# A change to a kernel

A Trainium2 kernel in raw Bass. Each change is traced through the code before it is run; then its result is given, and at the end why.

## The inputs

From the reference program:

~~~python
kernel_name = 'mk_flamingo_gated_d1_seqx_r8_68a506'
~~~

The reference program's inputs, by name, type and shape:

~~~text
x: float32 [8, 128, 256]
ctx_2048: float32 [8, 128, 256]
mask_Bx1x2048_fk1: float32 [8, 1, 256]
g_xattn: float32 [1]
g_ffn: float32 [1]
L0_xattn_Wq: float32 [128, 128]
L0_xattn_bq: float32 [128]
L0_xattn_Wk: float32 [128, 128]
L0_xattn_bk: float32 [128]
L0_xattn_Wv: float32 [128, 128]
L0_xattn_bv: float32 [128]
L0_ffn_W1: float32 [1024, 256]
L0_ffn_W2: float32 [256, 1024]
~~~

## The kernel

This version passes the check below. Parts that the changes do not touch are left out, as marked.

~~~python
from contextlib import ExitStack
import concourse.bass as bass
from concourse import mybir
F32 = mybir.dt.float32
BF16 = mybir.dt.bfloat16
F16 = mybir.dt.float16
ALU = mybir.AluOpType
ACT = mybir.ActivationFunctionType
AX_X = mybir.AxisListType.X
HD = 8
PARTS = 3
NEG = 1000000.0
EPS = 1e-5
ROUND = 1536.0
def gated_block(nc, x, ctx_in, mask, g_xattn, g_ffn, Wq, bq, Wk, bk, Wv, bv, W1, W2, out):
    B, C, T = x.shape
    H = C // HD
    FF = W1.shape[0]
    PAIRS = B // 2
    HP = H // 2
    SLOTS = B * HP
    QUADS = SLOTS // 2
    AHEAD = 13
    SPLIT_ROWS = PARTS * PARTS * HD
    MASK_ROW = SPLIT_ROWS
    SHIFT_ROW = 96
    K_MAX = SHIFT_ROW
    K_EXP = SHIFT_ROW + PARTS
    FC = FF // 128
    DC = T // 128
    RING = 4
    WN = float(FF * T)
    with ExitStack() as ctx:
        def sb(name, shape, dt):
            return ctx.enter_context(nc.sbuf_tensor(name, shape, dt))
        def psum(name, shape, dt):
            return ctx.enter_context(nc.psum_tensor(name, shape, dt))
        def sem(name):
            return ctx.enter_context(nc.semaphore(name))
        ps_exp = psum("ps_exp", [128, 2, 1024], F32)
        ps_max = psum("ps_max", [128, 2, 512], F32)
        ps_pv = psum("ps_pv", [128, 512], F32)
        ps_mix = psum("ps_mix", [128, 512], F32)
        x_sb = sb("x_sb", [128, B, T], F32)
# ... lines 45 to 47 left out
        mask_s = sb("mask_s", [128, B, DC], F32)
# ... lines 49 to 54 left out
        tg = sb("tg", [128, 2], F32)
        ident = sb("ident", [128, 128], F32)
        ident16 = sb("ident16", [128, 128], F16)
# ... lines 58 to 60 left out
        q_st = sb("q_st", [128, PAIRS, H, 2 * T], BF16)
# ... lines 62 to 65 left out
        V_LEN = 2 * DC * H * 16
        v_aug = sb("v_aug", [128, 2, V_LEN + 16], F32)
        probs = sb("probs", [128, RING, 1024], F32)
# ... lines 69 to 89 left out
        w_q = [q_st[:, 3, 4 * w:4 * w + 4, :].rearrange("p h t -> p (h t)").bitcast(F16) for w in range(2)]
        wsum = sb("wsum", [128, 2], F32)
        wmean = sb("wmean", [128, 2], F32)
        wscale = sb("wscale", [128, 2], F32)
        w1T = sb("w1T", [128, DC, FF], BF16)
        w2T = sb("w2T", [128, FC, T], BF16)
        h_big = [probs[:, 0:FF // 1024, :].rearrange("p a b -> p (a b)"), probs[:, 2:2 + FF // 1024, :].rearrange("p a b -> p (a b)")]
        hq = q_st[:, 0, 0:4, :].rearrange("p h t -> p (h t)").bitcast(F16).rearrange("p (i f) -> p i f", i=2)
        hT = q_st[:, 0, 4:8, :].rearrange("p h t -> p (h t)").rearrange("p (i f) -> p i f", i=2)
        y = gain
        yq = q_st[:, 0, FC, 0:T].bitcast(F16)
        yT = k_st[:, 0, 0:B, 0:T]
        sc = sb("sc", [128, B, 6], F32)
        mv2 = sb("mv2", [128, 2], F32)
        rstd2 = sb("rstd2", [128, 1], F32)
        hs = sb("hs", [128, B, 4], F32)
        ps_turn = [ps_exp[:, 0, 0:512], ps_exp[:, 0, 512:1024], ps_exp[:, 1, 0:512], ps_exp[:, 1, 512:1024]]
        stats2 = sb("stats2", [128, 6], F32)
        names = """ld_x ld_x1 ld_x_rest ld_mask_rest first_ready ld_c0 ld_c1 ld_mask ld_mflat ld_wq ld_wk ld_wv ld_bias ld_gates ld_w1 ld_w2
            consts parts_split parts_out mrow_in pad_in pad_more pad_last
            wT_ready weights_T mask_turned mask_s_ready ln_stats rstd_ready xn_ready mix_ready
            qk_ready qk_hi qk_res qk_mid qk_lo v_raw v_ready tg_ready
            max_scores max_done shift_neg shift_hi shift_split shift_in exp_scores exp_done pv_done pv_copied
            att_ready x2_ready dve pool stored w_sum w_tot w_scaled w_rounded w_quant w_trans w_copied
            ln2_stats rstd2_ready y_deq yq_ready yT_ready h_psum h_ready hq_ready hT_psum hT_ready
            o_psum o_ready""".split()
        S = {n: sem(n) for n in names}
        ld_stack = [sem(f"stack_in{p}") for p in range(PAIRS)]
        ld_low = [sem(f"stack_low_in{p}") for p in range(2)]
        ld_mask_rows = [sem(f"mask_rows_in{p}") for p in range(PAIRS)]
        STACK_DMAS = 2 * PARTS * PARTS
        FFN_AT = SLOTS + 3
        LAST = FFN_AT + B + 2
        SECOND_TURN = 2 - AHEAD
        PAIR_EVENTS = {"stats": -34, "xn": -33, "q": -32, "k": -30, "mid": -28, "v": 2 - AHEAD}
        ENTRY_EVENTS = {"shift": HP - AHEAD, "sel": HP + 2, "y_stats": HP + 4, "y_quant": HP + 6, "y_turn": HP + 7}
        def events(slot):
            use = [(w, p) for p in range(2, PAIRS) for w, at in PAIR_EVENTS.items() if slot == 2 * HP * p + at]
            return use + [(w, b) for b in range(B) for w, at in ENTRY_EVENTS.items() if slot == HP * b + at]
        MIX_USERS = ("q", "k", "v", "shift", "sel", "y_turn")
        mix_order = []
        for s in range(-AHEAD, LAST):
            mix_order += [u for u in events(s) if u[0] in MIX_USERS]
        mix_at = {u: n for n, u in enumerate(mix_order)}
        first_at = {("q", 0): ps_mix[:], ("k", 0): ps_pv[:], ("q", 1): ps_max[:, 0, :], ("k", 1): ps_max[:, 1, :],
                    ("v", 0): ps_turn[1], ("v", 1): ps_turn[2]}
        FIRST_ORDER = [("q", 0), ("k", 0), ("v", 0), ("q", 1), ("k", 1), ("v", 1)]
        def projected(eng, what, p):
            if p < 2:
                eng.wait_ge(S["first_ready"], FIRST_ORDER.index((what, p)) + 1)
                return first_at[(what, p)]
            eng.wait_ge(S["mix_ready"], mix_at[(what, p)] + 1)
            return ps_mix[:]
        mask_parts = nc.dram_tensor("mask_parts", (2 * PARTS, B * T), BF16, kind="Internal").ap()
        block = ctx.enter_context(nc.Block())
        def q_at(b, h):
            return q_st[:, b // 2, h, (b % 2) * T:(b % 2 + 1) * T]
        def k_at(b, h):
            return k_st[:, b // 2, h, (b % 2) * T:(b % 2 + 1) * T]
        def hw_dmas(p):
            return STACK_DMAS - (PARTS if p < 2 else 0)
        def qk_p(p):
            return qk_p1 if p == 1 else qk_pm
        def load_ctx(eng, p):
            eng.dma_start(c_sb[:, p % 2, :].rearrange("c (b t) -> c b t", b=2),
                          ctx_in[2 * p:2 * p + 2].rearrange("b c t -> c b t")).then_inc(S[f"ld_c{p % 2}"], 16)
        @block.sync
        def _(sp):
            sp.dma_start(mflat[:, 0, :], mask.rearrange("b o (c s) -> (b o c) s", s=128)).then_inc(S["ld_mflat"], 16)
            sp.dma_start(x_sb[:, 0:2, :], x[0:2].rearrange("b c t -> c b t")).then_inc(S["ld_x"], 16)
            sp.dma_start(wqkv[:, 0, :], Wq).then_inc(S["ld_wq"], 16)
            load_ctx(sp, 0)
            sp.dma_start(wqkv[:, 1, :], Wk).then_inc(S["ld_wk"], 16)
            def load_mask(b0, b1, done):
                sp.dma_start(mask_b[:, b0:b1, :].rearrange("p b t -> p (b t)"),
                             mask[b0:b1].rearrange("b o t -> o (b t)").to_broadcast([128, (b1 - b0) * T])).then_inc(done, 16)
            load_mask(0, 4, S["ld_mask"])
            sp.dma_start(wqkv[:, 2, :], Wv).then_inc(S["ld_wv"], 16)
            def padding(p0, p1, done):
                n = (p1 - p0) * H * 2
                for st, lo, hi, tile in ((q_st, MASK_ROW + 9, SHIFT_ROW, zero_t), (k_st, MASK_ROW + 9, SHIFT_ROW, zero_t),
                                         (k_st, SHIFT_ROW, K_EXP, one_t)):
                    sp.dma_start(st[lo:hi, p0:p1, :, :].rearrange("r p h (b t) -> r (p h b) t", b=2),
                                 tile[0:hi - lo, :].unsqueeze(1).to_broadcast([hi - lo, n, T])).then_inc(done, 16)
            def last_padding():
                for st, lo, hi in ((q_st, MASK_ROW + 9, SHIFT_ROW), (k_st, MASK_ROW + 9, K_EXP)):
                    sp.dma_start(st[lo:hi, PAIRS - 1, :, :], st[lo:hi, 1, :, :]).then_inc(S["pad_last"], 16)
            def build_stack(p):
                for part, ready in enumerate(("qk_hi", "qk_mid", "qk_lo")):
                    for o, st in ((0, q_st), (1, k_st)):
                        if o and part == 2 and p < 2:
                            continue
                        sp.wait_ge(S[ready], 2 * p + o + 1)
                        for other in range(PARTS):
                            c = PARTS * other + part if o else PARTS * part + other
                            sp.dma_start(st[HD * c:HD * (c + 1), p, :, :], qk_p(p)[:, o, part, :]).then_inc(ld_stack[p], 16)
            def shift_rows(b):
                for part in range(PARTS):
                    if part == 0:
                        sp.wait_ge(S["shift_hi"], b + 1)
                    if part == 1:
                        sp.wait_ge(S["shift_split"], b + 1)
                    dst = q_st[SHIFT_ROW + part:SHIFT_ROW + part + 1, b // 2, :, (b % 2) * T:(b % 2 + 1) * T]
                    sp.dma_start(dst, negm_p[:, part, :]).then_inc(S["shift_in"], 16)
# ... lines 194 to 229 left out
            def link(ins):
                n[0] += 1
                ins.then_inc(S["pool"], 1)
                pool.wait_ge(S["pool"], n[0])
# ... lines 234 to 241 left out
            def inverse_std(var, r, minus, done):
                link(nc.gpsimd.tensor_scalar(r, var, EPS, None, ALU.add))
                nc.gpsimd.tensor_tensor(r, r, minus, ALU.pow).then_inc(done, 1)
            def pair_std(p):
                pool.wait_ge(S["ln_stats"], p + 1)
                inverse_std(mv[:, :, 1], rstd[:], minus_half[:], S["rstd_ready"])
# ... lines 248 to 262 left out
            def mask_rows(p):
                for o, st in ((0, q_st), (1, k_st)):
                    src = mrow[:, o, p * 2 * T:(p + 1) * 2 * T].unsqueeze(1)
                    pool.dma_start(st[MASK_ROW:MASK_ROW + 9, p, :, :],
                                   src.to_broadcast([9, H, 2 * T])).then_inc(ld_mask_rows[p], 16)
            def low_stack(p):
                pool.wait_ge(S["qk_lo"], 2 * p + 2)
                for other in range(PARTS):
                    c = PARTS * other + 2
                    pool.dma_start(k_st[HD * c:HD * (c + 1), p, :, :], qk_p(p)[:, 1, 2, :]).then_inc(ld_low[p], 16)
            def low_parts(p):
                for o in range(2):
                    pool.wait_ge(S["qk_mid"], 2 * p + o + 1)
                    nc.gpsimd.tensor_tensor(qk_pm[:, o, 2, :], qk[:, o, :], qk_pm[:, o, 1, :], ALU.subtract).then_inc(S["qk_lo"], 1)
            def residue(p):
                for o in range(2):
                    pool.wait_ge(S["qk_hi"], 2 * p + o + 1)
                    nc.gpsimd.tensor_tensor(qk[:, o, :], qk[:, o, :], qk_pm[:, o, 0, :], ALU.subtract).then_inc(S["qk_res"], 1)
            def mask_v(p):
                pool.wait_ge(S["v_raw"], p + 1)
                if p == 0:
                    pool.wait_ge(S["mask_s_ready"], 1)
                v = v_aug[:, p % 2, 0:V_LEN].rearrange("s (i n) -> s i n", i=2 * DC)
                v = v.rearrange("s i (h d) -> s i h d", h=H)
                m = mask_s[:, 2 * p:2 * p + 2, :].rearrange("s b c -> s (b c)").unsqueeze(2).unsqueeze(3)
                v = v[:, :, :, 0:HD]
                nc.gpsimd.tensor_tensor(v, v, m.to_broadcast([128, 2 * DC, H, HD]), ALU.mult).then_inc(S["v_ready"], 1)
# ... lines 290 to 300 left out
            def shift_low(b):
                pool.wait_ge(S["shift_hi"], b + 1)
                link(nc.gpsimd.tensor_tensor(negm[:], negm[:], negm_p[:, 0, :], ALU.subtract))
                link(nc.gpsimd.tensor_copy(negm_p[:, 1, :], negm[:]))
                nc.gpsimd.tensor_tensor(negm_p[:, 2, :], negm[:], negm_p[:, 1, :], ALU.subtract).then_inc(S["shift_split"], 1)
# ... lines 306 to 328 left out
        def _(act):
# ... lines 330 to 337 left out
            def high_parts(p):
                if p == 2:
                    act.wait_ge(ld_stack[0], 16 * hw_dmas(0))
                    act.wait_ge(ld_low[0], 16 * PARTS)
                if p == 3:
                    act.wait_ge(ld_stack[2], 16 * hw_dmas(2))
                for o in range(2):
                    act.wait_ge(S["qk_ready"], 2 * p + o + 1)
                    nc.scalar.activation(qk_p(p)[:, o, 0, :], qk[:, o, :], ACT.Copy).then_inc(S["qk_hi"], 1)
            def middle_parts(p):
                for o in range(2):
                    act.wait_ge(S["qk_res"], 2 * p + o + 1)
                    nc.scalar.activation(qk_p(p)[:, o, 1, :], qk[:, o, :], ACT.Copy).then_inc(S["qk_mid"], 1)
            high_parts(0)
            middle_parts(0)
            for w in range(2):
                act.wait_ge(S["ld_w2"] if w else S["ld_w1"], 16)
                if w:
                    act.wait_ge(S["w_sum"], 1)
                nc.scalar.activation(junk, w_nat[w], ACT.Abs, accum_out=wsum[:, w:w + 1]).then_inc(S["w_sum"], 1)
            def round_weights(w):
                act.wait_ge(S["w_scaled"], w + 1)
                nc.scalar.activation(w_q[w], w_nat[w], ACT.Copy, bias=ROUND,
                                     scale=wscale[:, w:w + 1]).then_inc(S["w_rounded"], 1)
            round_weights(0)
            high_parts(1)
            middle_parts(1)
            round_weights(1)
            for w in range(2):
                act.wait_ge(S["w_trans"], w + 1)
                for half in range(2):
                    src = ps_exp[:, w, half * 512:(half + 1) * 512].bitcast(F16)
                    if w == 0:
                        dst = w1T[:, :, :].rearrange("d k (c p) -> d c k p", c=FC)[:, 4 * half:4 * half + 4]
                        src = src.rearrange("d (c k p) -> d c k p", c=4, k=DC)
                    else:
                        dst = w2T[:, 4 * half:4 * half + 4, :]
                        src = src.rearrange("f (c d) -> f c d", c=4)
                    nc.scalar.activation(dst, src, ACT.Copy, bias=-ROUND).then_inc(S["w_copied"], 1)
            def silu(b):
                act.wait_ge(S["h_psum"], b + 1)
                act.wait_ge(S["y_deq"], b + 1)
                if b >= 2:
                    act.wait_ge(S["hq_ready"], b - 1)
                nc.scalar.activation(h_big[b % 2], ps_exp[:, b % 2, :], ACT.Silu,
                                     scale=sc[:, b, 3:4]).then_inc(S["h_ready"], 1)
            def h_turned(b):
                act.wait_ge(S["hT_psum"], b + 1)
                if b >= 2:
                    act.wait_ge(S["o_psum"], b - 1)
                nc.scalar.activation(hT[:, b % 2, :], ps_max[:, b % 2, :].bitcast(F16), ACT.Copy,
                                     bias=-ROUND).then_inc(S["hT_ready"], 1)
            for s in range(-AHEAD, LAST):
                if 0 <= s < SLOTS:
                    act.wait_ge(S["exp_scores"], s + 1)
                    if s == 0:
                        act.wait_ge(S["w_sum"], 2)
                    if s == 2:
                        act.wait_ge(ld_stack[1], 16 * hw_dmas(1))
                        act.wait_ge(ld_low[1], 16 * PARTS)
                    if s >= RING:
                        act.wait_ge(S["pv_done"], (s - RING) // 2 + 1)
                    nc.scalar.activation(probs[:, s % RING, :], ps_exp[:, s % 2, :], ACT.Exp).then_inc(S["exp_done"], 1)
                if s % 2 and 3 <= s < SLOTS + 2:
                    q = (s - 3) // 2
                    act.wait_ge(S["pv_done"], q + 1)
                    if q == 0:
                        act.wait_ge(S["pad_more"], 48)
                    if q >= 4 and q % 4 == 0:
                        act.wait_ge(S["mix_ready"], mix_at[("sel", q // 4 - 1)] + 1)
                    nc.scalar.activation(pv_sb[:, q % 4, :], ps_pv[:, 0:T], ACT.Copy).then_inc(S["pv_copied"], 1)
                for what, i in events(s):
                    if what == "k":
                        high_parts(i)
                    if what == "mid":
                        middle_parts(i)
                    if what == "y_turn":
                        act.wait_ge(S["mix_ready"], mix_at[("y_turn", i)] + 1)
                        nc.scalar.activation(yT[:, i, :], ps_mix[:, 0:T // 2].bitcast(F16), ACT.Copy,
                                             bias=-ROUND).then_inc(S["yT_ready"], 1)
                t = s - FFN_AT
                if 0 <= t < B:
                    silu(t)
                if 1 <= t < B + 1:
                    h_turned(t - 1)
        @block.vector
        def _(dve):
            n = [0]
            def link(ins):
                n[0] += 1
                ins.then_inc(S["dve"], 1)
                dve.wait_ge(S["dve"], n[0])
            def pair_stats(p):
                dve.wait_ge(S["ld_x_rest"] if p >= 2 else S["ld_x1"] if p else S["ld_x"], 16)
                for i in range(2):
                    link(nc.vector.bn_stats(stats[:, i, :], x_sb[:, 2 * p + i, :]))
                link(nc.vector.bn_aggr(mv[:, 0, :], stats[:, 0, :]))
                nc.vector.bn_aggr(mv[:, 1, :], stats[:, 1, :]).then_inc(S["ln_stats"], 1)
            def pair_normalise(p):
                dve.wait_ge(S["rstd_ready"], p + 1)
                if p:
                    projected(dve, "q", p - 1)
                for i in range(2):
                    nc.vector.tensor_scalar(xn[:, i * T:(i + 1) * T], x_sb[:, 2 * p + i, :], mv[:, i, 0:1],
                                            rstd[:, i:i + 1], ALU.subtract, ALU.mult).then_inc(S["xn_ready"], 1)
            def evac_qk(what, p):
                o = "qk".index(what)
                src = projected(dve, what, p)
                if o == 0 and p in (0, 2):
                    dve.wait_ge(S["ld_mask_rest"] if p else S["ld_mask"], 16)
                if p >= 1:
                    dve.wait_ge(S["qk_lo"], 2 * p + o - 1)
                b = bq_s[:] if o == 0 else bias2[:, 1:2]
                nc.vector.scalar_tensor_tensor(out=qk[:, o, :], in0=src, scalar=b,
                                               in1=mask_b[:, 2 * p:2 * p + 2, :].rearrange("p b t -> p (b t)"),
                                               op0=ALU.add, op1=ALU.mult).then_inc(S["qk_ready"], 1)
            def evac_v(p):
                src = projected(dve, "v", p)
                if p >= 2:
                    dve.wait_ge(S["pv_done"], H // 4 * 2 * (p - 1))
                out_v = v_aug[:, p % 2, 0:V_LEN].rearrange("s (i h d) -> s i h d", i=2 * DC, h=H)[:, :, :, 0:HD]
                in_v = src.rearrange("s (i h d) -> s i h d", i=2 * DC, h=H)
                bias = bv_b[:].rearrange("s (i h d) -> s i h d", i=1, h=H).to_broadcast([128, 2 * DC, H, HD])
                nc.vector.tensor_tensor(out_v, in_v, bias, ALU.add).then_inc(S["v_raw"], 1)
            dve.wait_ge(S["ld_mflat"], 16)
            link(nc.vector.tensor_scalar(mneg[:, 1, :], mflat[:, 0, :], -NEG, NEG, ALU.mult, ALU.add))
# ... lines 464 to 470 left out
            link(nc.vector.tensor_scalar(bq_s[:], bias2[:, 0:1], HD ** -0.5, None, ALU.mult))
            def turn_projection(o):
                dve.wait_ge(S["wT_ready"], o + 1)
                src = ps_turn[o][:, 0:128]
                dst = wT[:, o, :]
                if o < 2:
                    src = src.rearrange("c (h d) -> c d h", d=HD)
                    dst = dst.rearrange("c (d h) -> c d h", d=HD)
                nc.vector.tensor_scalar(dst, src, HD ** -0.5 if o == 0 else 1.0, None, ALU.mult).then_inc(S["weights_T"], 1)
            def split(p, step):
                for o in range(2):
                    dve.wait_ge(S["qk_mid" if step == 2 else "qk_hi"], 2 * p + o + 1)
                    dst = qk_p(p)[:, o, 2, :] if step == 2 else qk[:, o, :]
                    nc.vector.tensor_tensor(dst, qk[:, o, :], qk_p(p)[:, o, step - 1, :],
                                            ALU.subtract).then_inc(S["qk_lo" if step == 2 else "qk_res"], 1)
            def weight_scales():
                dve.wait_ge(S["w_tot"], 2)
                for w in range(2):
                    link(nc.vector.tensor_scalar(wmean[:, w:w + 1], ps_pv[:, w:w + 1], 1.0 / WN, 1e-5, ALU.mult, ALU.max))
                    nc.vector.reciprocal(wscale[:, w:w + 1], wmean[:, w:w + 1]).then_inc(S["w_scaled"], 1)
            def clip_weights(w):
                dve.wait_ge(S["w_rounded"], w + 1)
                nc.vector.tensor_scalar(w_q[w], w_q[w], ROUND - 1.0, ROUND + 1.0, ALU.max, ALU.min).then_inc(S["w_quant"], 1)
            def row_max(g, hh):
                b, h = g // HP, 2 * (g % HP) + hh
                dve.wait_ge(S["max_scores"], 2 * g + hh + 1)
                if h == 0 and b >= 2:
                    dve.wait_ge(S["mix_ready"], mix_at[("shift", b - 2)] + 1)
                nc.vector.tensor_reduce(mx[:, b % 2, :].rearrange("t (c h) -> t h c", c=2)[:, h, :],
                                        ps_max[:, hh, :].rearrange("t (c s) -> t c s", c=2), AX_X,
                                        ALU.max).then_inc(S["max_done"], 1)
            def shift_high(b):
                dve.wait_ge(S["mix_ready"], mix_at[("shift", b)] + 1)
                if b >= 1:
                    dve.wait_ge(S["shift_in"], 16 * PARTS * b)
                link(nc.vector.tensor_scalar(negm[:], ps_mix[0:H, 0:T], -1.0, None, ALU.mult))
                nc.vector.tensor_copy(negm_p[:, 0, :], negm[:]).then_inc(S["shift_hi"], 1)
            def attention_out(b):
                dve.wait_ge(S["mix_ready"], mix_at[("sel", b)] + 1)
                if b >= 1:
                    dve.wait_ge(S["x2_ready"], b)
                link(nc.vector.reciprocal(rec[:], ps_mix[:, T:2 * T]))
                nc.vector.tensor_tensor(att[:], ps_mix[:, 0:T], rec[:], ALU.mult).then_inc(S["att_ready"], 1)
            def y_stats(b):
                dve.wait_ge(S["x2_ready"], b + 1)
                link(nc.vector.bn_stats(stats2[:], x_sb[:, b, :]))
                nc.vector.bn_aggr(mv2[:], stats2[:]).then_inc(S["ln2_stats"], 1)
            def quant_scale(v, at):
                link(nc.vector.tensor_reduce(at[0], v, AX_X, ALU.max, apply_absolute_value=True))
                link(nc.vector.tensor_scalar(at[1], at[0], 1e-5, 1.0 / 127.0, ALU.max, ALU.mult))
                link(nc.vector.reciprocal(at[2], at[1]))
            def y_quant(b):
                at = [sc[:, b, i:i + 1] for i in range(4)]
                dve.wait_ge(S["rstd2_ready"], b + 1)
                link(nc.vector.tensor_scalar(y[:], x_sb[:, b, :], mv2[:, 0:1], rstd2[:], ALU.subtract, ALU.mult))
                quant_scale(y[:], at)
                nc.vector.tensor_scalar(at[3], at[1], wmean[:, 0:1], None, ALU.mult).then_inc(S["y_deq"], 1)
                if b >= 1:
                    dve.wait_ge(S["mix_ready"], mix_at[("y_turn", b - 1)] + 1)
                nc.vector.tensor_scalar(yq[:], y[:], at[2], ROUND, ALU.mult, ALU.add).then_inc(S["yq_ready"], 1)
            def h_quant(b):
                i = b % 2
                at = [hs[:, b, j:j + 1] for j in range(4)]
                dve.wait_ge(S["h_ready"], b + 1)
                quant_scale(h_big[i], at)
                if b >= 2:
                    dve.wait_ge(S["hT_psum"], b - 1)
                nc.vector.tensor_scalar(hq[:, i], h_big[i], at[2], ROUND, ALU.mult, ALU.add).then_inc(S["hq_ready"], 1)
                link(nc.vector.tensor_scalar(at[3], at[1], wmean[:, 1:2], tg[:, 1:2], ALU.mult, ALU.mult))
            def add_ffn(b):
                dve.wait_ge(S["o_psum"], b + 1)
                nc.vector.scalar_tensor_tensor(out=x_sb[:, b, :], in0=ps_pv[:, 0:T], scalar=hs[:, b, 3:4],
                                               in1=x_sb[:, b, :], op0=ALU.mult, op1=ALU.add).then_inc(S["o_ready"], 1)
            turn_projection(0)
            pair_normalise(0)
            turn_projection(1)
            for i in range(2):
                link(nc.vector.memset(v_aug[:, i], 0.0))
            evac_qk("q", 0)
            evac_qk("k", 0)
            split(0, 1)
            turn_projection(2)
            split(0, 2)
            pair_stats(1)
            for i in range(2):
                link(nc.vector.memset(v_aug[:, i, 0:V_LEN].rearrange("s (n d) -> s n d", d=16)[:, :, HD:HD + 1], 1.0))
            dve.wait_ge(S["mask_turned"], 1)
            link(nc.vector.tensor_copy(mask_s[:].rearrange("s b c -> s (b c)"), ps_turn[3][:, 0:B * DC]))
            dve.wait_ge(S["tg_ready"], 1)
            nc.vector.tensor_scalar(mask_s[:], mask_s[:], tg[:, 0:1], None, ALU.mult).then_inc(S["mask_s_ready"], 1)
            evac_v(0)
            pair_normalise(1)
            weight_scales()
            evac_qk("q", 1)
            evac_qk("k", 1)
            split(1, 1)
            clip_weights(0)
            split(1, 2)
            evac_v(1)
            for s in range(-AHEAD, LAST):
                if s + AHEAD < SLOTS:
                    row_max(s + AHEAD, 0)
                    row_max(s + AHEAD, 1)
                if s == SECOND_TURN:
                    clip_weights(1)
# ... lines 576 to 586 left out
                    if what == "sel":
                        attention_out(i)
                    if what == "y_stats":
                        y_stats(i)
                    if what == "y_quant":
                        y_quant(i)
                t = s - FFN_AT
                if 0 <= t < B:
                    h_quant(t)
                if 2 <= t < B + 2:
                    add_ffn(t - 2)
        @block.tensor
        def _(pe):
            pe.wait_ge(S["consts"], 5)
            def turn_projection(o, loaded):
                pe.wait_ge(S[loaded], 16)
                nc.tensor.transpose(ps_turn[o][:, 0:128], wqkv[:, o, :], ident[:]).then_inc(S["wT_ready"], 1)
            def take_mix(u):
                if mix_at[u] == 0:
                    pe.wait_ge(S["qk_ready"], 1)
                else:
                    what, i = mix_order[mix_at[u] - 1]
                    reader, count = {"q": ("qk_ready", 2 * i + 1), "k": ("qk_ready", 2 * i + 2), "v": ("v_raw", i + 1),
                                     "shift": ("shift_hi", i + 1), "sel": ("att_ready", i + 1),
                                     "y_turn": ("yT_ready", i + 1)}[what]
                    pe.wait_ge(S[reader], count)
            def project(what, i):
                bank = first_at[(what, i)] if i < 2 else ps_mix[:]
                if what == "q":
                    pe.wait_ge(S["weights_T"], 1)
                    pe.wait_ge(S["xn_ready"], 2 * i + 2)
                    return nc.tensor.matmul(bank, wT[:, 0, :], xn[:], start=True, stop=True)
                pe.wait_ge(S[f"ld_c{i % 2}"], 16 * (i // 2 + 1))
                if what == "k":
                    pe.wait_ge(S["weights_T"], 2)
                    return nc.tensor.matmul(bank, wT[:, 1, :], c_sb[:, i % 2, :], start=True, stop=True)
                pe.wait_ge(S["weights_T"], 3)
                for j in range(2 * DC):
                    ins = nc.tensor.matmul(bank[:, j * 128:(j + 1) * 128], c_sb[:, i % 2, j * 128:(j + 1) * 128],
                                           wT[:, 2, :], start=True, stop=True)
                return ins
            def into_mix(what, i):
                take_mix((what, i))
                if what in "qkv":
                    ins = project(what, i)
                elif what == "shift":
                    pe.wait_ge(S["max_done"], H * (i + 1))
                    for c in range(2):
                        ins = nc.tensor.transpose(ps_mix[0:H, c * 128:(c + 1) * 128],
                                                  mx[:, i % 2, c * H:(c + 1) * H], ident[:])
                elif what == "sel":
                    pe.wait_ge(S["consts"], 7)
                    pe.wait_ge(S["pv_copied"], 4 * (i + 1))
                    for o, sel in ((0, sel_o), (1, sel_s)):
                        for g in range(4):
                            ins = nc.tensor.matmul(ps_mix[32 * g:32 * g + 32, o * T:(o + 1) * T], sel[:],
                                                   pv_sb[:, g, :], start=True, stop=True)
                else:
                    pe.wait_ge(S["yq_ready"], i + 1)
                    for k in range(DC):
                        ins = nc.tensor.transpose(ps_mix[:, 64 * k:64 * (k + 1)].bitcast(F16),
                                                  yq[:, k * 128:(k + 1) * 128], ident16[:])
                ins.then_inc(S["mix_ready"], 1)
            turn_projection(0, "ld_wq")
            turn_projection(1, "ld_wk")
# ... lines 652 to 654 left out
            pe.wait_ge(S["ld_mflat"], 16)
            nc.tensor.transpose(ps_turn[3][:, 0:B * DC], mflat[:, 0, :], ident[0:16, 0:16]).then_inc(S["mask_turned"], 1)
            project("v", 0).then_inc(S["first_ready"], 1)
            def weight_totals():
                pe.wait_ge(S["qk_ready"], 2)
                for w in range(2):
                    pe.wait_ge(S["w_sum"], w + 1)
                    nc.tensor.matmul(ps_pv[:, w:w + 1], ones[:], wsum[:, w:w + 1], start=True, stop=True).then_inc(S["w_tot"], 1)
            def turn_weights(w):
                pe.wait_ge(S["w_quant"], w + 1)
                pe.wait_ge(S["v_raw"], w + 1)
                for half in range(2):
                    dst = ps_exp[:, w, half * 512:(half + 1) * 512].bitcast(F16)
                    for j in range(8):
                        c, a = 4 * half + j // 2, j % 2
                        src = w_q[0][:, c * T + a * 128:c * T + (a + 1) * 128] if w == 0 else \
                            w_q[1][:, a * FF + c * 128:a * FF + (c + 1) * 128]
                        ins = nc.tensor.transpose(dst[:, j * 128:(j + 1) * 128], src, ident16[:])
                ins.then_inc(S["w_trans"], 1)
            weight_totals()
            for what in "qkv":
                project(what, 1).then_inc(S["first_ready"], 1)
            turn_weights(0)
            def max_scores(g, hh):
# ... lines 679 to 694 left out
                for c in range(2):
                    ins = nc.tensor.matmul(ps_max[:, hh, c * T:(c + 1) * T], q_at(b, h)[0:K_MAX, c * 128:(c + 1) * 128],
                                           k_at(b, h)[0:K_MAX, :], start=True, stop=True)
                ins.then_inc(S["max_scores"], 1)
            def exp_scores(g):
                b = g // HP
                if g % HP == 0:
                    pe.wait_ge(S["shift_in"], 16 * PARTS * (b + 1))
                if g == 0:
                    pe.wait_ge(S["w_copied"], 4)
                if g >= 2:
                    pe.wait_ge(S["exp_done"], g - 1)
                for hh in range(2):
                    h = 2 * (g % HP) + hh
                    for c in range(2):
                        o = hh * 512 + c * T
                        ins = nc.tensor.matmul(ps_exp[:, g % 2, o:o + T], k_at(b, h)[0:K_EXP, c * 128:(c + 1) * 128],
                                               q_at(b, h)[0:K_EXP, :], start=True, stop=True)
                ins.then_inc(S["exp_scores"], 1)
            def attend(q, c):
                b = q // 4
                if c == 0:
                    pe.wait_ge(S["exp_done"], 2 * q + 2)
                    pe.wait_ge(S["v_ready"], b // 2 + 1)
                    if q:
                        pe.wait_ge(S["pv_copied"], q)
                for j in range(4):
                    h = 4 * (q % 4) + j
                    g = 2 * q + j // 2
                    o = (j % 2) * 512 + c * T
                    v0 = ((b % 2 * DC + c) * H + h) * 16
                    ins = nc.tensor.matmul(ps_pv[32 * j:32 * j + 32, 0:T], v_aug[:, b // 2 % 2, v0:v0 + 32],
                                           probs[:, g % RING, o:o + T], start=(c == 0), stop=(c == 1))
                if c == 1:
                    ins.then_inc(S["pv_done"], 1)
            def up(b):
                pe.wait_ge(S["yT_ready"], b + 1)
                if b >= 2:
                    pe.wait_ge(S["h_ready"], b - 1)
                for o in range(0, FF, 512):
                    for k in range(DC):
                        ins = nc.tensor.matmul(ps_exp[:, b % 2, o:o + 512], yT[:, b, k * 128:(k + 1) * 128],
                                               w1T[:, k, o:o + 512], start=(k == 0), stop=(k == DC - 1))
                ins.then_inc(S["h_psum"], 1)
            def turn_h(b):
                pe.wait_ge(S["hq_ready"], b + 1)
                if b >= 2:
                    pe.wait_ge(S["hT_ready"], b - 1)
                for c in range(FC):
                    ins = nc.tensor.transpose(ps_max[:, b % 2, 64 * c:64 * (c + 1)].bitcast(F16),
                                              hq[:, b % 2, c * 128:(c + 1) * 128], ident16[:])
                ins.then_inc(S["hT_psum"], 1)
            def down(b):
                pe.wait_ge(S["hT_ready"], b + 1)
                if b >= 1:
                    pe.wait_ge(S["o_ready"], b)
                for c in range(FC):
                    ins = nc.tensor.matmul(ps_pv[:, 0:T], hT[:, b % 2, c * 128:(c + 1) * 128], w2T[:, c, :],
                                           start=(c == 0), stop=(c == FC - 1))
                ins.then_inc(S["o_psum"], 1)
            for s in range(-AHEAD, LAST):
                if 0 <= s < SLOTS:
                    exp_scores(s)
                if s + AHEAD < SLOTS:
                    max_scores(s + AHEAD, 0)
                if 2 <= s < SLOTS + 2:
                    attend(s // 2 - 1, s % 2)
                if s + AHEAD < SLOTS:
                    max_scores(s + AHEAD, 1)
                if s == SECOND_TURN:
                    turn_weights(1)
                for what, i in events(s):
                    if what in MIX_USERS:
                        into_mix(what, i)
                t = s - FFN_AT
                if 0 <= t < B:
                    up(t)
                if 1 <= t < B + 1:
                    turn_h(t - 1)
                if 2 <= t < B + 2:
                    down(t - 2)
_INS = ["x", "ctx_2048", "mask_Bx1x2048_fk1", "g_xattn", "g_ffn", "L0_xattn_Wq", "L0_xattn_bq", "L0_xattn_Wk",
        "L0_xattn_bk", "L0_xattn_Wv", "L0_xattn_bv", "L0_ffn_W1", "L0_ffn_W2"]
def kernel(**inputs):
    import numpy as np
    import concourse.bacc as bacc
    from concourse.bass_utils import run_bass_kernel_spmd
    nc = bacc.Bacc("TRN2", target_bir_lowering=False, num_devices=1)
    arrays, args = {}, []
    for name in _INS:
        a = np.ascontiguousarray(inputs[name])
        arrays[f"in_{name}"] = a
        args.append(nc.dram_tensor(f"in_{name}", a.shape, mybir.dt.from_np(a.dtype), kind="ExternalInput").ap())
    args.append(nc.dram_tensor("out_0", arrays["in_x"].shape, F32, kind="ExternalOutput").ap())
    gated_block(nc, *args)
    r = run_bass_kernel_spmd(nc, [arrays], core_ids=[0])
    return r.results[0]["out_0"]
~~~

## The check

Each version is built for the chip and then run in the instruction-level simulator with its race detector on. The run must end, and the outputs must be finite and agree with the reference within bounds. A version can fail by a data race, a semaphore race, a deadlock, NaN or inf, wrong values, a read of memory that it has not written, or a refusal by the build. The simulator fills memory that was never written with NaN and refuses most reads of bytes that still belong to an earlier tile.

## Change 1, to the kernel above

~~~diff
--- before.py
+++ after.py
@@ -93,7 +93,8 @@
         wscale = sb("wscale", [128, 2], F32)
         w1T = sb("w1T", [128, DC, FF], BF16)
         w2T = sb("w2T", [128, FC, T], BF16)
-        h_big = [probs[:, 0:FF // 1024, :].rearrange("p a b -> p (a b)"), probs[:, 2:2 + FF // 1024, :].rearrange("p a b -> p (a b)")]
+        down_gain = sb("down_gain", [128, 1], F32)
+        h_big = [q_st[:, 1, 4 * i:4 * i + 4, :].rearrange("p h t -> p (h t)").bitcast(F32) for i in range(2)]
         hq = q_st[:, 0, 0:4, :].rearrange("p h t -> p (h t)").bitcast(F16).rearrange("p (i f) -> p i f", i=2)
         hT = q_st[:, 0, 4:8, :].rearrange("p h t -> p (h t)").rearrange("p (i f) -> p i f", i=2)
         y = gain
@@ -111,25 +112,29 @@
             qk_ready qk_hi qk_res qk_mid qk_lo v_raw v_ready tg_ready
             max_scores max_done shift_neg shift_hi shift_split shift_in exp_scores exp_done pv_done pv_copied
             att_ready x2_ready dve pool stored w_sum w_tot w_scaled w_rounded w_quant w_trans w_copied
-            ln2_stats rstd2_ready y_deq yq_ready yT_ready h_psum h_ready hq_ready hT_psum hT_ready
+            ln2_stats rstd2_ready y_deq yq_ready yT_ready h_psum tanh_ready h_ready hq_ready hT_psum hT_ready
             o_psum o_ready""".split()
         S = {n: sem(n) for n in names}
         ld_stack = [sem(f"stack_in{p}") for p in range(PAIRS)]
         ld_low = [sem(f"stack_low_in{p}") for p in range(2)]
         ld_mask_rows = [sem(f"mask_rows_in{p}") for p in range(PAIRS)]
         STACK_DMAS = 2 * PARTS * PARTS
-        FFN_AT = SLOTS + 3
-        LAST = FFN_AT + B + 2
+        EARLY = B - 3
+        FFN_AT = [SLOTS - AHEAD + 1 + 3 * t for t in range(B)]
+        LAST = FFN_AT[-1] + 5
         SECOND_TURN = 2 - AHEAD
         PAIR_EVENTS = {"stats": -34, "xn": -33, "q": -32, "k": -30, "mid": -28, "v": 2 - AHEAD}
         ENTRY_EVENTS = {"shift": HP - AHEAD, "sel": HP + 2, "y_stats": HP + 4, "y_quant": HP + 6, "y_turn": HP + 7}
+        FFN_EVENTS = {"up": 0, "turn_h": 3, "down": 4, "hidden": 1}
         def events(slot):
             use = [(w, p) for p in range(2, PAIRS) for w, at in PAIR_EVENTS.items() if slot == 2 * HP * p + at]
-            return use + [(w, b) for b in range(B) for w, at in ENTRY_EVENTS.items() if slot == HP * b + at]
-        MIX_USERS = ("q", "k", "v", "shift", "sel", "y_turn")
+            use += [(w, b) for b in range(B) for w, at in ENTRY_EVENTS.items() if slot == HP * b + at]
+            return use + [(w, t) for w, at in FFN_EVENTS.items() for t in range(B) if slot == FFN_AT[t] + at]
+        def uses_mix(u):
+            return u[0] in ("q", "k", "v", "shift", "sel", "y_turn") or u[0] in ("turn_h", "down") and u[1] < EARLY
         mix_order = []
         for s in range(-AHEAD, LAST):
-            mix_order += [u for u in events(s) if u[0] in MIX_USERS]
+            mix_order += [u for u in events(s) if uses_mix(u)]
         mix_at = {u: n for n, u in enumerate(mix_order)}
         first_at = {("q", 0): ps_mix[:], ("k", 0): ps_pv[:], ("q", 1): ps_max[:, 0, :], ("k", 1): ps_max[:, 1, :],
                     ("v", 0): ps_turn[1], ("v", 1): ps_turn[2]}
@@ -140,6 +145,17 @@
                 return first_at[(what, p)]
             eng.wait_ge(S["mix_ready"], mix_at[(what, p)] + 1)
             return ps_mix[:]
+        def ffn_done(eng, what, t):
+            if t < EARLY:
+                eng.wait_ge(S["mix_ready"], mix_at[(what, t)] + 1)
+            else:
+                eng.wait_ge(S["hT_psum" if what == "turn_h" else "o_psum"], t - EARLY + 1)
+        def up_bank(t):
+            return ps_max[:].rearrange("p a b -> p (a b)") if t < EARLY else ps_exp[:, t % 2, :]
+        def turn_bank(t):
+            return ps_mix[:] if t < EARLY else ps_max[:, t % 2, :]
+        def down_bank(t):
+            return (ps_mix if t < EARLY else ps_pv)[:, 0:T]
         mask_parts = nc.dram_tensor("mask_parts", (2 * PARTS, B * T), BF16, kind="Internal").ap()
         block = ctx.enter_context(nc.Block())
         def q_at(b, h):
@@ -374,18 +390,17 @@
                         dst = w2T[:, 4 * half:4 * half + 4, :]
                         src = src.rearrange("f (c d) -> f c d", c=4)
                     nc.scalar.activation(dst, src, ACT.Copy, bias=-ROUND).then_inc(S["w_copied"], 1)
-            def silu(b):
-                act.wait_ge(S["h_psum"], b + 1)
-                act.wait_ge(S["y_deq"], b + 1)
-                if b >= 2:
-                    act.wait_ge(S["hq_ready"], b - 1)
-                nc.scalar.activation(h_big[b % 2], ps_exp[:, b % 2, :], ACT.Silu,
-                                     scale=sc[:, b, 3:4]).then_inc(S["h_ready"], 1)
-            def h_turned(b):
-                act.wait_ge(S["hT_psum"], b + 1)
-                if b >= 2:
-                    act.wait_ge(S["o_psum"], b - 1)
-                nc.scalar.activation(hT[:, b % 2, :], ps_max[:, b % 2, :].bitcast(F16), ACT.Copy,
+            def half_tanh(t):
+                act.wait_ge(S["h_psum"], t + 1)
+                act.wait_ge(S["y_deq"], t + 1)
+                if t >= 2:
+                    act.wait_ge(S["hq_ready"], t - 1)
+                nc.scalar.activation(h_big[t % 2], up_bank(t), ACT.Tanh, scale=sc[:, t, 3:4]).then_inc(S["tanh_ready"], 1)
+            def h_turned(t):
+                ffn_done(act, "turn_h", t)
+                if t >= 2:
+                    ffn_done(act, "down", t - 2)
+                nc.scalar.activation(hT[:, t % 2, :], turn_bank(t).bitcast(F16), ACT.Copy,
                                      bias=-ROUND).then_inc(S["hT_ready"], 1)
             for s in range(-AHEAD, LAST):
                 if 0 <= s < SLOTS:
@@ -415,11 +430,10 @@
                         act.wait_ge(S["mix_ready"], mix_at[("y_turn", i)] + 1)
                         nc.scalar.activation(yT[:, i, :], ps_mix[:, 0:T // 2].bitcast(F16), ACT.Copy,
                                              bias=-ROUND).then_inc(S["yT_ready"], 1)
-                t = s - FFN_AT
-                if 0 <= t < B:
-                    silu(t)
-                if 1 <= t < B + 1:
-                    h_turned(t - 1)
+                    if what == "up":
+                        half_tanh(i)
+                    if what == "turn_h":
+                        h_turned(i)
         @block.vector
         def _(dve):
             n = [0]
@@ -488,6 +502,7 @@
                 for w in range(2):
                     link(nc.vector.tensor_scalar(wmean[:, w:w + 1], ps_pv[:, w:w + 1], 1.0 / WN, 1e-5, ALU.mult, ALU.max))
                     nc.vector.reciprocal(wscale[:, w:w + 1], wmean[:, w:w + 1]).then_inc(S["w_scaled"], 1)
+                link(nc.vector.tensor_scalar(down_gain[:], wmean[:, 1:2], tg[:, 1:2], 1.0 / 127.0, ALU.mult, ALU.mult))
             def clip_weights(w):
                 dve.wait_ge(S["w_rounded"], w + 1)
                 nc.vector.tensor_scalar(w_q[w], w_q[w], ROUND - 1.0, ROUND + 1.0, ALU.max, ALU.min).then_inc(S["w_quant"], 1)
@@ -524,49 +539,30 @@
                 dve.wait_ge(S["rstd2_ready"], b + 1)
                 link(nc.vector.tensor_scalar(y[:], x_sb[:, b, :], mv2[:, 0:1], rstd2[:], ALU.subtract, ALU.mult))
                 quant_scale(y[:], at)
-                nc.vector.tensor_scalar(at[3], at[1], wmean[:, 0:1], None, ALU.mult).then_inc(S["y_deq"], 1)
+                nc.vector.tensor_scalar(at[3], at[1], wmean[:, 0:1], 0.5, ALU.mult, ALU.mult).then_inc(S["y_deq"], 1)
                 if b >= 1:
                     dve.wait_ge(S["mix_ready"], mix_at[("y_turn", b - 1)] + 1)
                 nc.vector.tensor_scalar(yq[:], y[:], at[2], ROUND, ALU.mult, ALU.add).then_inc(S["yq_ready"], 1)
-            def h_quant(b):
-                i = b % 2
-                at = [hs[:, b, j:j + 1] for j in range(4)]
-                dve.wait_ge(S["h_ready"], b + 1)
-                quant_scale(h_big[i], at)
-                if b >= 2:
-                    dve.wait_ge(S["hT_psum"], b - 1)
-                nc.vector.tensor_scalar(hq[:, i], h_big[i], at[2], ROUND, ALU.mult, ALU.add).then_inc(S["hq_ready"], 1)
-                link(nc.vector.tensor_scalar(at[3], at[1], wmean[:, 1:2], tg[:, 1:2], ALU.mult, ALU.mult))
-            def add_ffn(b):
-                dve.wait_ge(S["o_psum"], b + 1)
-                nc.vector.scalar_tensor_tensor(out=x_sb[:, b, :], in0=ps_pv[:, 0:T], scalar=hs[:, b, 3:4],
-                                               in1=x_sb[:, b, :], op0=ALU.mult, op1=ALU.add).then_inc(S["o_ready"], 1)
-            turn_projection(0)
-            pair_normalise(0)
-            turn_projection(1)
-            for i in range(2):
-                link(nc.vector.memset(v_aug[:, i], 0.0))
-            evac_qk("q", 0)
-            evac_qk("k", 0)
-            split(0, 1)
-            turn_projection(2)
-            split(0, 2)
-            pair_stats(1)
-            for i in range(2):
-                link(nc.vector.memset(v_aug[:, i, 0:V_LEN].rearrange("s (n d) -> s n d", d=16)[:, :, HD:HD + 1], 1.0))
-            dve.wait_ge(S["mask_turned"], 1)
-            link(nc.vector.tensor_copy(mask_s[:].rearrange("s b c -> s (b c)"), ps_turn[3][:, 0:B * DC]))
-            dve.wait_ge(S["tg_ready"], 1)
-            nc.vector.tensor_scalar(mask_s[:], mask_s[:], tg[:, 0:1], None, ALU.mult).then_inc(S["mask_s_ready"], 1)
-            evac_v(0)
-            pair_normalise(1)
-            weight_scales()
-            evac_qk("q", 1)
-            evac_qk("k", 1)
-            split(1, 1)
-            clip_weights(0)
-            split(1, 2)
-            evac_v(1)
+            def hidden(t):
+                h = h_big[t % 2]
+                at = [hs[:, t, j:j + 1] for j in range(4)]
+                half = sc[:, t, 3:4]
+                dve.wait_ge(S["tanh_ready"], t + 1)
+                nc.vector.scalar_tensor_tensor(out=h, in0=h, scalar=1.0, in1=up_bank(t), op0=ALU.add,
+                                               op1=ALU.mult).then_inc(S["h_ready"], 1)
+                dve.wait_ge(S["h_ready"], t + 1)
+                link(nc.vector.tensor_reduce(at[0], h, AX_X, ALU.max, apply_absolute_value=True))
+                link(nc.vector.tensor_scalar(at[1], at[0], half, 1e-5, ALU.mult, ALU.max))
+                link(nc.vector.reciprocal(at[2], at[1]))
+                link(nc.vector.tensor_scalar(at[2], at[2], half, 127.0, ALU.mult, ALU.mult))
+                if t >= 2:
+                    ffn_done(dve, "turn_h", t - 2)
+                nc.vector.tensor_scalar(hq[:, t % 2], h, at[2], ROUND, ALU.mult, ALU.add).then_inc(S["hq_ready"], 1)
+                link(nc.vector.tensor_tensor(at[3], at[1], down_gain[:], ALU.mult))
+            def add_ffn(t):
+                ffn_done(dve, "down", t)
+                nc.vector.scalar_tensor_tensor(out=x_sb[:, t, :], in0=down_bank(t), scalar=hs[:, t, 3:4],
+                                               in1=x_sb[:, t, :], op0=ALU.mult, op1=ALU.add).then_inc(S["o_ready"], 1)
             for s in range(-AHEAD, LAST):
                 if s + AHEAD < SLOTS:
                     row_max(s + AHEAD, 0)
@@ -590,11 +586,10 @@
                         y_stats(i)
                     if what == "y_quant":
                         y_quant(i)
-                t = s - FFN_AT
-                if 0 <= t < B:
-                    h_quant(t)
-                if 2 <= t < B + 2:
-                    add_ffn(t - 2)
+                    if what == "down":
+                        add_ffn(i)
+                    if what == "hidden":
+                        hidden(i)
         @block.tensor
         def _(pe):
             pe.wait_ge(S["consts"], 5)
@@ -608,7 +603,8 @@
                     what, i = mix_order[mix_at[u] - 1]
                     reader, count = {"q": ("qk_ready", 2 * i + 1), "k": ("qk_ready", 2 * i + 2), "v": ("v_raw", i + 1),
                                      "shift": ("shift_hi", i + 1), "sel": ("att_ready", i + 1),
-                                     "y_turn": ("yT_ready", i + 1)}[what]
+                                     "y_turn": ("yT_ready", i + 1), "turn_h": ("hT_ready", i + 1),
+                                     "down": ("o_ready", i + 1)}[what]
                     pe.wait_ge(S[reader], count)
             def project(what, i):
                 bank = first_at[(what, i)] if i < 2 else ps_mix[:]
@@ -641,6 +637,10 @@
                         for g in range(4):
                             ins = nc.tensor.matmul(ps_mix[32 * g:32 * g + 32, o * T:(o + 1) * T], sel[:],
                                                    pv_sb[:, g, :], start=True, stop=True)
+                elif what == "turn_h":
+                    ins = turn_h(i)
+                elif what == "down":
+                    ins = down(i)
                 else:
                     pe.wait_ge(S["yq_ready"], i + 1)
                     for k in range(DC):
@@ -727,31 +727,41 @@
                                            probs[:, g % RING, o:o + T], start=(c == 0), stop=(c == 1))
                 if c == 1:
                     ins.then_inc(S["pv_done"], 1)
-            def up(b):
-                pe.wait_ge(S["yT_ready"], b + 1)
-                if b >= 2:
-                    pe.wait_ge(S["h_ready"], b - 1)
+            def up(t):
+                pe.wait_ge(S["yT_ready"], t + 1)
+                if t == 0:
+                    pe.wait_ge(S["max_done"], 2 * SLOTS)
+                elif t < EARLY:
+                    pe.wait_ge(S["h_ready"], t)
+                elif t < EARLY + 2:
+                    pe.wait_ge(S["exp_done"], SLOTS)
+                else:
+                    pe.wait_ge(S["h_ready"], t - 1)
                 for o in range(0, FF, 512):
                     for k in range(DC):
-                        ins = nc.tensor.matmul(ps_exp[:, b % 2, o:o + 512], yT[:, b, k * 128:(k + 1) * 128],
+                        ins = nc.tensor.matmul(up_bank(t)[:, o:o + 512], yT[:, t, k * 128:(k + 1) * 128],
                                                w1T[:, k, o:o + 512], start=(k == 0), stop=(k == DC - 1))
                 ins.then_inc(S["h_psum"], 1)
-            def turn_h(b):
-                pe.wait_ge(S["hq_ready"], b + 1)
-                if b >= 2:
-                    pe.wait_ge(S["hT_ready"], b - 1)
+            def turn_h(t):
+                pe.wait_ge(S["hq_ready"], t + 1)
+                if t >= EARLY:
+                    pe.wait_ge(S["h_ready"], EARLY)
+                if t >= EARLY + 2:
+                    pe.wait_ge(S["hT_ready"], t - 1)
                 for c in range(FC):
-                    ins = nc.tensor.transpose(ps_max[:, b % 2, 64 * c:64 * (c + 1)].bitcast(F16),
-                                              hq[:, b % 2, c * 128:(c + 1) * 128], ident16[:])
-                ins.then_inc(S["hT_psum"], 1)
-            def down(b):
-                pe.wait_ge(S["hT_ready"], b + 1)
-                if b >= 1:
-                    pe.wait_ge(S["o_ready"], b)
+                    ins = nc.tensor.transpose(turn_bank(t)[:, 64 * c:64 * (c + 1)].bitcast(F16),
+                                              hq[:, t % 2, c * 128:(c + 1) * 128], ident16[:])
+                return ins
+            def down(t):
+                pe.wait_ge(S["hT_ready"], t + 1)
+                if t == EARLY:
+                    pe.wait_ge(S["pv_copied"], QUADS)
+                if t > EARLY:
+                    pe.wait_ge(S["o_ready"], t)
                 for c in range(FC):
-                    ins = nc.tensor.matmul(ps_pv[:, 0:T], hT[:, b % 2, c * 128:(c + 1) * 128], w2T[:, c, :],
+                    ins = nc.tensor.matmul(down_bank(t), hT[:, t % 2, c * 128:(c + 1) * 128], w2T[:, c, :],
                                            start=(c == 0), stop=(c == FC - 1))
-                ins.then_inc(S["o_psum"], 1)
+                return ins
             for s in range(-AHEAD, LAST):
                 if 0 <= s < SLOTS:
                     exp_scores(s)
@@ -764,15 +774,14 @@
                 if s == SECOND_TURN:
                     turn_weights(1)
                 for what, i in events(s):
-                    if what in MIX_USERS:
+                    if uses_mix((what, i)):
                         into_mix(what, i)
-                t = s - FFN_AT
-                if 0 <= t < B:
-                    up(t)
-                if 1 <= t < B + 1:
-                    turn_h(t - 1)
-                if 2 <= t < B + 2:
-                    down(t - 2)
+                    elif what == "turn_h":
+                        turn_h(i).then_inc(S["hT_psum"], 1)
+                    elif what == "down":
+                        down(i).then_inc(S["o_psum"], 1)
+                    elif what == "up":
+                        up(i)
 _INS = ["x", "ctx_2048", "mask_Bx1x2048_fk1", "g_xattn", "g_ffn", "L0_xattn_Wq", "L0_xattn_bq", "L0_xattn_Wk",
         "L0_xattn_bk", "L0_xattn_Wv", "L0_xattn_bv", "L0_ffn_W1", "L0_ffn_W2"]
 def kernel(**inputs):
~~~

### Trace

1. Hunks in order.
 - Buffers: new `down_gain` [128,1]. `h_big` moves from `probs` to `q_st[:, 1, ...]`, viewed as F32.
 - Schedule: `tanh_ready` is added. `FFN_AT` becomes a list, with `EARLY`, `FFN_EVENTS` and `uses_mix`; `turn_h` and `down` of early entries join the `ps_mix` order.
 - Helpers: `ffn_done` chooses the semaphore to wait on; `up_bank`, `turn_bank` and `down_bank` choose among ps_max, ps_mix, ps_exp and ps_pv.
 - ScalarE: `silu` becomes `half_tanh`; `h_turned` uses the helpers; both are called from events.
 - VectorE: `weight_scales` gains a write of `down_gain`; `y_deq` gains a factor 0.5; `h_quant` becomes `hidden`; `add_ffn` is rewritten. The same hunk takes out a run of calls from `turn_projection(0)` to `evac_v(1)`. The loop tail calls `add_ffn` and `hidden`.
 - TensorE: `take_mix` gains two readers; `up`, `turn_h`, `down` and the loop are rewritten.

2. Sizes. `ident[0:16, 0:16]` turns `mflat` into B*DC = 16 columns. The up output fills `ps_exp[:, b % 2, :]`, so FF = 1024 and FC = 8. `attend` uses `b = q // 4` with four heads per quad, so H = 16, C = 128, HP = 8. `w_q` for one w holds 4·2T F16 values, and w_q[0] is indexed up to FC*T, so 8T fits exactly. Two 256-column halves fill a 512 bank, so T = 256, DC = 2, B = 8. Then PAIRS = 4, SLOTS = 64, QUADS = 32, EARLY = 5, `FFN_AT` = 52, 55, ..., 73, LAST = 78.

3. `h_big`: does the view fit? Four heads of 512 BF16 are 2048 values of 2 bytes, which is 1024 F32. That matches the up output. Pair 1 of `q_st` serves entries 2 and 3, whose `exp_scores` end at slot 31. `half_tanh(0)` waits `h_psum >= 1`, and TensorE raises it at slot 52, after those matmuls in its program order. The Trainium skill's TensorE page says MATMULs start and complete in program order, so the reads are over. Closed.

4. ps_max for `up`: the last `max_scores` issue is at s = 50, and `up(0)` at slot 52 waits `max_done >= 128`. Middle trip t = 2 waits `h_ready >= 2`, which is after `hidden(1)` has read the bank pair. At t = 5, `up` moves to ps_exp slot 1 under `exp_done >= 64`; at t = 7 it waits `h_ready >= 6`, the reader of t = 5. `turn_h(5)` enters ps_max after `h_ready >= 5`, the last early reader. Closed.

5. ps_mix for `turn_h` and `down`: `take_mix` waits for the preceding user's reader, `hT_ready` at i + 1 where that user is a `turn_h`, `o_ready` at i + 1 where it is a `down`. The entry order is fixed by `mix_order`, built from the same `events`. For late entries `ffn_done` counts `t - EARLY + 1`, so 1, 2, 3 for t = 5, 6, 7, matching one increment each. `down(5)` into ps_pv waits `pv_copied >= 32`. Closed.

6. `hidden`: `in1=up_bank(t)` is the only PSUM tensor input, with `h` in SBUF, so the one-PSUM-input rule holds. Its read of ps_max follows `tanh_ready`, so ScalarE has left the banks. The scale: tanh(x/2) + 1, times raw psum, times `half`, is x·sigmoid(x). `at[1]` is the clamped absolute maximum, `at[2]` becomes half·127/max, and `at[3]` uses max·wmean·tg/127. The arithmetic is consistent.

7. The removed run of calls. Which semaphores went with it? `turn_projection(o)` carries `.then_inc(S["weights_T"], 1)`, `pair_normalise` raises `xn_ready`, `evac_qk` raises `qk_ready`, `evac_v` raises `v_raw`, and `weight_scales` raises `w_scaled`. It also held the `v_aug` memsets and the `mask_s_ready` increment. Do the added lines call them anew? After `add_ffn` the new text goes straight to `for s in range(-AHEAD, LAST):`. The definitions of `turn_projection`, `weight_scales`, `split` and `evac_qk` stay, but the startup calls do not return.

8. Could an unprinted line supply the calls? Lines 464 to 470 stand before `def turn_projection(o)`, so they cannot be calls of that definition. Lines 576 to 586 are inside the slot loop, after `row_max`. The other unprinted parts are outside the vector block, where this local function is out of reach; the passing code already supplied exactly three `weights_T` increments from VectorE, matching the thresholds 1, 2 and 3. The printed lines thus leave no source before the loop.

9. VectorE's first trip, s = -13: `s + AHEAD` = 0, so `row_max(0, 0)` waits `max_scores >= 1`. That is raised only by TensorE's `max_scores` in its own slot loop.

10. TensorE's start: `turn_projection(0, "ld_wq")` and the next one can run, since they need only loads and consts. Lines 652 to 654 are unprinted. The printed `project("v", 0)` then comes before the slot loop, and for "v" it executes `pe.wait_ge(S["weights_T"], 3)`. The count stays at 0. Later `weight_totals` would also need `qk_ready >= 2`. So TensorE never reaches `max_scores`, and VectorE never leaves `row_max(0, 0)`.

11. The other engines follow. ScalarE's `high_parts(0)` waits `qk_ready >= 1`. `build_stack(0)`, where it is issued, waits `qk_hi`. `mask_v(0)` waits `v_raw >= 1`. Does any bad read happen before the stop? The unwritten `v_aug` and `mask_s` would be read by `attend` and `mask_v`, both behind stuck waits. `down_gain` would be read by `hidden` at slot 53, likewise unreachable.

12. Ranking: the missing startup calls stop the kernel on every schedule: TensorE waits on `weights_T`, VectorE on `max_scores`, and nothing else can raise either. The unwritten buffers of step 11 are real but sit behind that stop. The new FFN schedule itself closed at each place traced. The forecast is a deadlock at startup.

Verdict before the run: it deadlocks (chance of passing: 2 in 100).

### Result

The version deadlocked.

~~~text
DeadlockException: Deadlock detected!
simulate(): machine quiescent with 23 timeline(s) still parked — deadlock:
  core 0 I-1504: parked on SemWait { wait: SyncWait { sync_type: semaphore, id: 124, ant_name: Some("weights_T"), wait_mode: sem_ge_imm, wait_value: Some(1), wait_reg: None }, receive_overhead_ns: 12 }
  core 0 I-267: parked on SemWait { wait: SyncWait { sync_type: semaphore, id: 135, ant_name: Some("qk_lo"), wait_mode: sem_ge_imm, wait_value: Some(2), wait_reg: None }, receive_overhead_ns: 8 }
  core 0 I-445: parked on SemWait { wait: SyncWait { sync_type: semaphore, id: 131, ant_name: Some("qk_ready"), wait_mode: sem_ge_imm, wait_value: Some(1), wait_reg: None }, receive_overhead_ns: 8 }
  core 0 I-69: parked on SemWait { wait: SyncWait { sync_type: semaphore, id: 132, ant_name: Some("qk_hi"), wait_mode: sem_ge_imm, wait_value: Some(1), wait_reg: None }, receive_overhead_ns: 0 }
  core 0 I-851: parked on SemWait { wait: SyncWait { sync_type: semaphore, id: 139, ant_name: Some("max_scores"), wait_mode: sem_ge_imm, wait_value: Some(1), wait_reg: None }, receive_overhead_ns: 7 }
[cut]
~~~

## Trying a fix

Step 7 found this fault. TensorE is parked on `weights_T` >= 1, likely inside lines 652 to 654 and so before step 10's threshold of 3; `max_scores` >= 1 is step 9's wait. `qk_ready`, `qk_hi` and `qk_lo` follow. The message is cut. The startup calls must return before the slot loop.

~~~diff
--- before.py
+++ after.py
@@ -564,4 +564,30 @@
                 nc.vector.scalar_tensor_tensor(out=x_sb[:, t, :], in0=down_bank(t), scalar=hs[:, t, 3:4],
                                                in1=x_sb[:, t, :], op0=ALU.mult, op1=ALU.add).then_inc(S["o_ready"], 1)
+            turn_projection(0)
+            pair_normalise(0)
+            turn_projection(1)
+            for i in range(2):
+                link(nc.vector.memset(v_aug[:, i], 0.0))
+            evac_qk("q", 0)
+            evac_qk("k", 0)
+            split(0, 1)
+            turn_projection(2)
+            split(0, 2)
+            pair_stats(1)
+            for i in range(2):
+                link(nc.vector.memset(v_aug[:, i, 0:V_LEN].rearrange("s (n d) -> s n d", d=16)[:, :, HD:HD + 1], 1.0))
+            dve.wait_ge(S["mask_turned"], 1)
+            link(nc.vector.tensor_copy(mask_s[:].rearrange("s b c -> s (b c)"), ps_turn[3][:, 0:B * DC]))
+            dve.wait_ge(S["tg_ready"], 1)
+            nc.vector.tensor_scalar(mask_s[:], mask_s[:], tg[:, 0:1], None, ALU.mult).then_inc(S["mask_s_ready"], 1)
+            evac_v(0)
+            pair_normalise(1)
+            weight_scales()
+            evac_qk("q", 1)
+            evac_qk("k", 1)
+            split(1, 1)
+            clip_weights(0)
+            split(1, 2)
+            evac_v(1)
             for s in range(-AHEAD, LAST):
                 if s + AHEAD < SLOTS:
~~~

The restored run supplies `weights_T`, `xn_ready`, `qk_ready`, `v_raw` and `w_scaled` in the order of the passing kernel, so TensorE reaches `max_scores`. `weight_scales()` follows the `tg_ready` wait, so `down_gain` reads a written `tg`. The risk is a second fault in the FFN schedule, hidden until now: its bank hand-overs through `h_ready`, `hT_ready` and `o_ready` close when recounted for t = 0 to 7, and left-out lines remain a smaller risk. Chance of passing: 89 in 100.

The patched version passed the check.

The run confirms that the one hunk cures the fault and that the patched version passes. It was not run on a chip. The hunk puts back the removed calls and keeps the new FFN schedule, so nothing of the change is given up. Beyond the first kernel's startup, these calls run one more wait, that of the `link` which the change itself put into `weight_scales`. Placing the `weights_T` wait at 1 inside lines 652 to 654 remains a guess at left-out lines, which the patch does not rest on.

## Why change 1 failed

The rule comes from the code: a `wait_ge` passes only if some instruction raises its semaphore far enough, and a `def` issues no instruction until it is called. Before the change, the run of calls between `add_ffn` and the slot loop protected these waits. A chip would hang too (not run): the waits are in the program, and the Trainium skill's page on debugging hangs lists an unsatisfiable set of semaphore waits as a cause.

The trace in hindsight. The forecast before the change's run was right. Step 7 decided it, by listing what left with the removed calls; steps 9 and 10 built the chain of waits. Step 10 named the printed `weights_T` wait at 3 in `project("v", 0)`; the message shows a park at 1, which likely lies in the omitted lines 652 to 654 that the step set aside.

The unwritten `v_aug`, `mask_s` and `down_gain` of step 11 have the same cause and are mended by the same hunk: the memsets, the `mask_s` writes and the call of `weight_scales()` are in the patched version. Its pass also supports, in the simulator, the FFN schedule closed in steps 3 to 6.

To carry over. When a change rewrites local functions of an engine's block, check that the calls that stood after their definitions return with them: list each semaphore those calls raised, and for each wait on it find increments, on any engine, that still reach the count and do not themselves depend on that wait being passed.
